# A change to a kernel

A Trainium2 kernel in raw Bass. Each change is traced through the code before it is run; then its result is given, and at the end why.

## The inputs

From the reference program:

~~~python
kernel_name = 'mk_xattn_ffn_d1_seqx_r4_1f0990'
~~~

The reference program's inputs, by name, type and shape:

~~~text
x: float32 [16, 256, 512]
ctx_2048: float32 [16, 256, 512]
L0_xattn_Wq: float32 [512, 512]
L0_xattn_bq: float32 [512]
L0_xattn_Wk: float32 [512, 512]
L0_xattn_bk: float32 [512]
L0_xattn_Wv: float32 [512, 512]
L0_xattn_bv: float32 [512]
L0_xattn_Wo: float32 [512, 512]
L0_xattn_bo: float32 [512]
L0_ffn_gate_weight: float32 [8, 512]
L0_ffn_gate_up_weights: float32 [8, 704, 512]
L0_ffn_down_weights: float32 [8, 512, 352]
L0_ffn_shared_gate_up: float32 [1408, 512]
L0_ffn_shared_down: float32 [512, 704]
~~~

## The kernel

This version passes the check below. Parts that the changes do not touch are left out, as marked.

~~~python
from contextlib import ExitStack
import concourse.bass as bass
from concourse import mybir
F32 = mybir.dt.float32
BF16 = mybir.dt.bfloat16
U32 = mybir.dt.uint32
I32 = mybir.dt.int32
ALU = mybir.AluOpType
ACT = mybir.ActivationFunctionType
X = mybir.AxisListType.X
P = 128
D = 512
KC = D // P
H, HD = 16, 32
T = 16 * 256
NT = T // P
SUB = 2
BT = SUB * P
NB = T // BT
GT = P // H
NG = P // GT
UG = 4
NU = NG // UG
E, F = 8, 352
FS = 704
TOPK = 2
EPS = 1e-5
BANK = 512
SLOTS = T * TOPK // P + E
SH_STEPS = 8
F_CH = [(0, 128), (128, 128), (256, 96)]
FS_CH = [(i * P, min(P, FS - i * P)) for i in range((FS + P - 1) // P)]
GB = 3
SHARED_FIRST = 12
# ... lines 35 to 51 stand in the diff
    if i < 0:
        return [n for n in names if n in IS_AHEAD]
    if i == NB:
        return [n for n in names if n in IS_BEHIND]
    return [n for n in names if not (i == 0 and n in IS_BEHIND) and not (i == NB - 1 and n in IS_AHEAD)]
def earlier_fills(step, i):
    mine = {name for name, bank in FULL_PASS if bank == BANK_OF[step]}
    if isinstance(i, int):
# ... lines 60 to 63 left out
class Chain:
    def __init__(self, engine, sem):
        self.engine, self.sem, self.n, self.passes = engine, sem, 0, 0
# ... lines 67 to 71 left out
    def mark(self, instruction):
        self.n += 1
        return instruction.then_inc(self.sem, 1)
    def wait(self):
        self.engine.wait_ge(self.sem, self.passes + self.n)
    def link(self, instruction):
        self.mark(instruction)
        self.wait()
def build(nc, x, ctx_t, wq_t, bq, wk_t, bk, wv_t, bv, wo_t, bo, wgate_t, wgu_t, wdn_t, wsgu_t, wsdn_t, out):
    with ExitStack() as whole:
        def sem(name):
            return whole.enter_context(nc.semaphore(name))
        def dram(name, shape, dt):
            return nc.dram_tensor(name, shape, dt).ap()
        z_d = dram("z_rows", [T, D], F32)
        zt_d = dram("z_columns", [NB, P, KC, BT], F32)
        x1_d = dram("x1_rows", [T, D], F32)
        base_d = dram("base_rows", [T, D], F32)
        y_d = dram("expert_rows", [SLOTS * P, D], F32)
        token_d = dram("slot_tokens", [SLOTS * P, 1], I32)
        def sb(name, shape, dt, stack=whole):
            return stack.enter_context(nc.sbuf_tensor(name, shape, dt))
        psum_a = whole.enter_context(nc.psum_tensor("psum_a", [P, NU * BANK], F32))
        psum_b = [whole.enter_context(nc.psum_tensor(f"psum_b{i}", [P, BANK], F32)) for i in range(4)]
        def bank_ap(step):
            kind, i = BANK_OF[step][0], int(BANK_OF[step][1])
            return psum_a[:, i * BANK:(i + 1) * BANK] if kind == "A" else psum_b[i][:, :]
        ident = sb("ident", [P, P], F32)
# ... lines 100 to 104 left out
        wsgu = sb("wsgu", [P, KC, 2 * FS], F32)
        wsdn = sb("wsdn", [P, len(FS_CH), D], F32)
        one = ExitStack()
        wq = sb("wq", [P, KC, D], F32, one)
        wk = sb("wk", [P, KC, D], F32, one)
        wv = sb("wv", [P, KC, D], F32, one)
        wo = sb("wo", [P, KC, D], F32, one)
        wgate = sb("wgate", [P, KC, E], F32, one)
        bias3 = sb("bias3", [P, 4 * D], BF16, one)
        ones3 = sb("ones3", [P, BT], BF16, one)
        onehot = sb("onehot", [GT, P], BF16, one)
        other = sb("other", [GT, UG, P], BF16, one)
        own = sb("own", [P, GT], F32, one)
        neg_half = sb("neg_half", [P, 1], F32, one)
        x_sb = sb("x_sb", [P, SUB, D], F32, one)
        x_res = sb("x_res", [P, SUB, D], F32, one)
        xn = sb("xn", [P, SUB, D], F32, one)
        xn_t = sb("xn_t", [P, KC, BT], F32, one)
        cx_t = sb("cx_t", [P, KC, BT], F32, one)
        q_t = sb("q_t", [HD, BT, H], F32, one)
        k_t = sb("k_t", [HD, BT, H], F32, one)
        v_t = sb("v_t", [HD, BT, H], F32, one)
        v_p = sb("v_p", [P, SUB * NG, HD], F32, one)
        sc = sb("sc", [P, SUB, NG, H], F32, one)
        ex = sc
        pr = sb("pr", [P, SUB, NG, H], F32, one)
        row_max = sb("row_max", [P, SUB, NG], F32, one)
        row_sum = sb("row_sum", [P, SUB, NG], F32, one)
        row_inv = sb("row_inv", [P, SUB, NG], F32, one)
        spread = sb("spread", [P, SUB, NG, P], F32, one)
        spread_t = sb("spread_t", [P, SUB, NG * P], F32, one)
        at_t = xn_t
        x1 = sb("x1", [P, SUB, D], F32, one)
        z = sb("z", [P, SUB, D], F32, one)
        z_t = sb("z_t", [P, KC, BT], F32, one)
        stats = sb("stats", [P, 2 * SUB, 6], F32, one)
        mv = sb("mv", [P, 2 * SUB, 2], F32, one)
        var_eps = sb("var_eps", [P, 2 * SUB], F32, one)
        rstd = sb("rstd", [P, 2 * SUB], F32, one)
        b_raw = spread[0:3, 0].rearrange("p g n -> p (g n)")[:, 0:4 * D]
        b_rest = spread[0:3, 1].rearrange("p g n -> p (g n)")[:, 0:4 * D]
        b_part = [spread_t[0:3, 0, 0:4 * D], spread_t[0:3, 1, 0:4 * D], v_t[0:3].rearrange("p t h -> p (t h)")[:, 0:4 * D]]
        b_bf = q_t[0:3].rearrange("p t h -> p (t h)")[:, 0:4 * D].bitcast(BF16)[:, 0:4 * D]
        one.close()
        two = ExitStack()
        wgu = sb("wgu", [P, KC, E * 2 * F], F32, two)
        wdn = sb("wdn", [P, len(F_CH), E * D], F32, two)
        zt_in = sb("zt_in", [P, 2, KC, BT], F32, two)
        base = sb("base", [P, 2, SUB, D], F32, two)
        gather_ix = sb("gather_ix", [P, 2], I32, two)
        pos_ix = sb("pos_ix", [P, STAGES, TOPK], U32, two)
        tok_ix = sb("tok_ix", [P, STAGES], I32, two)
        three = ExitStack()
        gate_act = sb("gate_act", [P, GB, BT], F32, three)
        sh_t = sb("sh_t", [P, len(FS_CH), BT], F32, three)
# ... lines 160 to 185 left out
        zg = sb("zg", [P, 2, D], F32, four)
        zg_t = sb("zg_t", [P, 2, D], F32, four)
        silu = sb("silu", [P, 2, F], F32, four)
        act_t = sb("act_t", [P, 2, 3 * P], F32, four)
        y_sb = sb("y_sb", [P, 2, D], F32, four)
        four.close()
# ... lines 192 to 197 stand in the diff
        bias_ready = sem("bias_ready")
        x_loaded = sem("x_loaded")
        res_loaded = sem("res_loaded")
        x1_stored = sem("x1_stored")
        zt_stored = sem("zt_stored")
        cx_loaded = sem("cx_loaded")
        full = {b: sem(f"full_{b}") for b in sorted(set(BANK_OF.values()))}
        drained = {b: sem(f"drained_{b}") for b in full}
        xn_ready = sem("xn_ready")
        stat_ready = sem("stat_ready")
        rstd_ready = sem("rstd_ready")
# ... lines 209 to 219 left out
        dve_own = sem("dve_own")
        pool_own = sem("pool_own")
        def wait_full(eng, step, block):
            eng.wait_ge(full[BANK_OF[step]], earlier_fills(step, block) + 1)
        def wait_free(eng, step, block):
            n = earlier_fills(step, block)
            if not (isinstance(n, int) and n == 0):
                eng.wait_ge(drained[BANK_OF[step]], n)
        def wait_drained(eng, step, block):
            eng.wait_ge(drained[BANK_OF[step]], earlier_fills(step, block) + 1)
# ... lines 230 to 235 stand in the diff
            return i * (2 * SUB) + (2 * SUB + s + 1 - (SUB if isinstance(i, int) and i == NB - 1 else 0))
        w2_loaded = sem("w2_loaded")
        const2_ready = sem("const2_ready")
        r_shift = sem("r_shift")
        r_exp = sem("r_exp")
# ... lines 241 to 262 left out
        def rows(dram_ap, i):
            return dram_ap[bass.ds(i * BT, BT), :].rearrange("(s p) d -> p s d", p=P)
        @block.sync
        def _(sp):
# ... lines 267 to 270 left out
            def load_cx(i):
                sp.dma_start(cx_t[:, :, :], cx_v[:, :, bass.ds(i * BT, BT)]).then_inc(cx_loaded, 16)
            def load_w(w, src, done):
                sp.dma_start(w[:, :, :], src.rearrange("(c p) n -> p c n", p=P)).then_inc(done, 16)
            load_x(0)
            load_cx(0)
            load_w(wk, wk_t, wk_loaded)
            load_w(wq, wq_t, wq_loaded)
            load_w(wv, wv_t, wv_loaded)
# ... lines 280 to 284 left out
            wait_full(sp, "V1", -1)
# ... lines 286 to 290 left out
            def store_columns(i):
                wait_drained(sp, "Z1", i)
                settle(sp)
                sp.dma_start(zt_d[bass.ds(i - 1, 1)].rearrange("o p c t -> p (o c t)"), z_t[:, :, :].rearrange("p c t -> p (c t)")).then_inc(zt_stored, 16)
            def body(i, behind, ahead, ahead2):
# ... lines 296 to 300 left out
                if ahead2:
                    wait_full(sp, "V1", i)
                    settle(sp)
                    load_cx(i + 2)
                wait_drained(sp, "O1", i)
# ... lines 306 to 322 left out
            def load_block(i, b):
                sp.dma_start(zt_in[:, b, :, :], zt_d[bass.ds(i, 1)].rearrange("o p c t -> p (o c) t")).then_inc(sh_loaded[b], 16)
                sp.dma_start(base[:, b, :, :], rows(x1_d, i)).then_inc(sh_loaded[b], 16)
            def store_base(i, b, k, more):
                sp.wait_ge(sh_out, i * SH_STEPS + SH_STEPS)
                settle(sp)
                sp.dma_start(rows(base_d, i), base[:, b, :, :]).then_inc(base_stored[b], 16)
                if more:
                    sp.wait_ge(base_stored[b], k * 16 + 16)
                    settle(sp)
# ... lines 333 to 343 left out
            with sp.Fori(0, SLOTS // 2) as k:
                for b in range(2):
                    j = k * 2 + b
                    sp.wait_ge(d_out, j + 1)
                    settle(sp)
                    sp.dma_start(y_d[bass.ds(j * P, P), :], y_sb[:, b, :]).then_inc(y_stored[b], 16)
            def store_out(n, b):
                sp.wait_ge(c_done, n + 1)
                settle(sp)
# ... lines 353 to 359 left out
            for n in range((NB - SHARED_FIRST) * TAIL_TILES, NT):
                store_out(n, n % 2)
            for b in range(2):
                sp.wait_ge(out_stored[b], 16 * (NT // 2))
        @block.tensor
# ... lines 365 to 382 stand in the diff
                    wait_free(pe, step, i)
                    pe.wait_ge(xn_ready, (i + 1) * SUB + (s + 1))
# ... lines 385 to 397 stand in the diff
                    wait_free(pe, step, i)
                    pe.wait_ge(z_ready, (i - 1) * SUB + (s + 1))
                    for kc in range(KC):
                        last = nc.tensor.transpose(bank_ap(step)[:, kc * P:(kc + 1) * P], z[:, s, kc * P:(kc + 1) * P], ident[:, :])
                    last.then_inc(full[BANK_OF[step]], 1)
            def route(i):
                wait_free(pe, "L", i)
                wait_drained(pe, "Z0", i)
                wait_drained(pe, "Z1", i)
                for s in range(SUB):
# ... lines 408 to 415 stand in the diff
                    mm(o, onehot[:, :], other[:, :, :], True, False)
                    for g in range(UG):
                        t0 = s * P + (u * UG + g) * GT
                        last = mm(o[:, g * P:(g + 1) * P], q_t[:, t0:t0 + GT, :], k_t[:, t0:t0 + GT, :], False, g == UG - 1)
                    last.then_inc(full[BANK_OF[step]], 1)
            def v_pairs(i):
                for s in range(SUB):
                    step = f"VT{s}"
                    wait_free(pe, step, i)
                    settle(pe)
                    for g in range(NG):
                        t0 = s * P + g * GT
                        last = nc.tensor.transpose(bank_ap(step)[:, g * HD:(g + 1) * HD], v_t[:, t0:t0 + GT, :], ident[0:HD, 0:HD])
                    last.then_inc(full[BANK_OF[step]], 1)
            def transpose_weights(s, i):
                for u in range(NU):
                    step = f"T{s}{u}"
                    wait_free(pe, step, i)
                    pe.wait_ge(spread_ready, i * (SUB * NU) + (s * NU + u + 1))
                    for g in range(UG):
                        last = nc.tensor.transpose(bank_ap(step)[:, g * P:(g + 1) * P], spread[:, s, u * UG + g, :], ident[:, :])
                    last.then_inc(full[BANK_OF[step]], 1)
            def attend(s, i):
                step = f"P{s}"
                wait_free(pe, step, i)
                if s == 0:
                    for u in range(NU):
                        wait_drained(pe, f"T1{u}", i)
# ... lines 444 to 451 stand in the diff
                wait_drained(pe, f"P{s}", i)
                mm(bank_ap(step), ones3[:, 0:P], bias3[:, 3 * D:4 * D], True, False)
                for kc in range(KC):
                    last = mm(bank_ap(step), at_t[:, kc, s * P:(s + 1) * P], wo[:, kc, :], False, kc == KC - 1)
                last.then_inc(full[BANK_OF[step]], 1)
            def body(i, behind, ahead):
# ... lines 458 to 493 stand in the diff
                body(i, True, True)
            body(NB - 1, True, False)
            turn_z(NB)
            route(NB)
            def sh_bank(step):
                return psum_a[:, step * BANK:(step + 1) * BANK] if step < 4 else psum_b[step - 4][:, :]
            def sh_free(i, step):
                if not (isinstance(i, int) and i == 0):
                    pe.wait_ge(sh_out, (i - 1) * SH_STEPS + (step + 1))
            def gate_up(i, b, fs):
                for f in fs:
                    f0, fn = FS_CH[f]
                    sh_free(i, f)
                    for half in range(2):
                        for kc in range(KC):
                            last = mm(sh_bank(f)[0:fn, half * BT:(half + 1) * BT], wsgu[:, kc, half * FS + f0:half * FS + f0 + fn],
                                      zt_in[:, b, kc, :], kc == 0, kc == KC - 1)
                    last.then_inc(sh_full, 1)
            def down(i, b):
                n = len(FS_CH)
                for fs in (range(n - 1), range(n - 1, n)):
                    for s in range(SUB):
                        if fs[0] == 0:
                            sh_free(i, n + s)
                        for f in fs:
                            fn = FS_CH[f][1]
                            if s == 0:
                                pe.wait_ge(sh_out, i * SH_STEPS + (f + 1))
                            last = mm(sh_bank(n + s), sh_t[0:fn, f, s * P:(s + 1) * P], wsdn[0:fn, f, :], f == 0, f == n - 1)
                        if fs[0] == n - 1:
                            last.then_inc(sh_full, 1)
            def shared(i, b, k):
# ... lines 526 to 532 stand in the diff
            pe.wait_ge(ws_loaded, 48)
            pe.wait_ge(sh_loaded[0], 32)
            gate_up(0, 0, range(4))
            pe.wait_ge(r_cnt, 1)
            pe.wait_ge(const2_ready, 1)
            flat = cnt_b[:, :, :].rearrange("p n e -> p (n e)")
            mm(psum_b[3][:, 0:NT * E], upper[:, :], flat, True, True)
            mm(psum_b[3][:, NT * E:2 * NT * E], ones_b[:, :], flat, True, True).then_inc(r_rank, 1)
# ... lines 541 to 549 left out
            def g_bank(b, half):
                return psum_a[:, (2 * b + half) * BANK:(2 * b + half) * BANK + F]
            def turn_rows(j, b, k):
                pe.wait_ge(g_loaded[b], k * 16 + 16)
                if not (isinstance(j, int) and j == 0):
                    pe.wait_ge(t_out, j)
                for kc in range(KC):
                    last = nc.tensor.transpose(t_bank[:, kc * P:(kc + 1) * P], zg[:, b, kc * P:(kc + 1) * P], ident[:, :])
                last.then_inc(t_full, 1)
            def open_expert(j, b):
                e = pe.value_load(slot_expert[0:1, bass.ds(j, 1)], min_val=0, max_val=E - 1)
                pe.wait_ge(t_out, j + 1)
                if not (isinstance(j, int) and j < 2):
                    pe.wait_ge(g_out, j - 1)
                for half in range(2):
                    for kc in range(KC):
                        last = mm(g_bank(b, half), zg_t[:, b, kc * P:(kc + 1) * P], wgu[:, kc, bass.ds(e * (2 * F) + half * F, F)],
                                  kc == 0, kc == KC - 1)
                last.then_inc(g_full, 1)
                return e
            def turn_act(j, b):
                pe.wait_ge(g_out, j + 1)
                if not (isinstance(j, int) and j == 0):
                    pe.wait_ge(a_out, j)
                for f, (f0, fn) in enumerate(F_CH):
                    last = nc.tensor.transpose(a_bank[0:fn, f * P:(f + 1) * P], silu[:, b, f0:f0 + fn], ident[:, :])
                last.then_inc(a_full, 1)
            def close_expert(j, b):
                e = pe.value_load(slot_expert[0:1, bass.ds(j, 1)], min_val=0, max_val=E - 1)
                pe.wait_ge(a_out, j + 1)
                if not (isinstance(j, int) and j == 0):
                    pe.wait_ge(d_out, j)
                for f, (f0, fn) in enumerate(F_CH):
                    last = mm(d_bank[:, :], act_t[0:fn, b, f * P:(f + 1) * P], wdn[0:fn, f, bass.ds(e * D, D)],
                              f == 0, f == len(F_CH) - 1)
                last.then_inc(d_full, 1)
            pe.wait_ge(ids_float, 1)
            nc.tensor.transpose(psum_b[3][:, 0:SLOTS], id_rows[:, :], ident[0:SLOTS, 0:SLOTS]).then_inc(ids_turned, 1)
# ... lines 588 to 617 left out
        def _(act):
            def copy(o, i_):
                return nc.scalar.activation(o, i_, ACT.Copy)
            def heads_out(step, dst, b):
                view = dst[:, :, :].rearrange("p t (b c l) -> p b l c t", b=2, c=2)
                for l in range(4):
                    last = copy(view[:, b, l], bank_ap(step)[HD * l:HD * (l + 1), :].rearrange("p (c t) -> p c t", c=2))
                last.then_inc(drained[BANK_OF[step]], 1)
            def z_out(i):
                if not (isinstance(i, int) and i == 1):
                    act.wait_ge(zt_stored, (i - 1) * 16)
                for s in range(SUB):
                    wait_full(act, f"Z{s}", i)
                    copy(z_t[:, :, s * P:(s + 1) * P], bank_ap(f"Z{s}").rearrange("p (c t) -> p c t", c=KC)).then_inc(drained[BANK_OF[f"Z{s}"]], 1)
            def x_out(i):
                for s in range(SUB):
                    wait_full(act, f"X{s}", i)
                    copy(xn_t[:, :, s * P:(s + 1) * P], bank_ap(f"X{s}").rearrange("p (c t) -> p c t", c=KC)).then_inc(drained[BANK_OF[f"X{s}"]], 1)
# ... lines 636 to 641 stand in the diff
                if ahead:
                    x_out(i)
                for s in range(SUB):
# ... lines 645 to 665 stand in the diff
                act.dma_start(b_raw[:, part * D:(part + 1) * D], b.partition_broadcast(3)).then_inc(bias_loaded, 16)
            x_out(-1)
            projected(-1, "K0", k_t, 0)
            projected(-1, "K1", k_t, 1)
            projected(-1, "V1", v_t, 1)
# ... lines 671 to 677 left out
            def sh_bank(step):
                return psum_a[:, step * BANK:(step + 1) * BANK] if step < 4 else psum_b[step - 4][:, :]
            def gate(i, f):
# ... lines 681 to 684 left out
                nc.scalar.activation(gate_act[0:fn, f % GB, :], sh_bank(f)[0:fn, 0:BT], ACT.Silu).then_inc(silu_ready, 1)
# ... lines 686 to 690 left out
            def step(j, b, k):
                act.wait_ge(g_full, j + 1)
                nc.scalar.activation(silu[:, b, :], psum_a[:, 2 * b * BANK:2 * b * BANK + F], ACT.Silu).then_inc(g_silu, 1)
                if not (isinstance(j, int) and j == 0):
                    rows_out(j - 1, 1 - b, k - 1 + b)
                act.wait_ge(a_full, j + 1)
                copy(act_t[:, b, 0:2 * P], a_bank[:, 0:2 * P])
                copy(act_t[0:F_CH[2][1], b, 2 * P:3 * P], a_bank[0:F_CH[2][1], 2 * P:3 * P]).then_inc(a_out, 1)
            def rows_out(j, b, k):
                act.wait_ge(d_full, j + 1)
                if not (isinstance(j, int) and j < 2):
                    act.wait_ge(y_stored[b], k * 16)
                copy(y_sb[:, b, :], d_bank[:, :]).then_inc(d_out, 1)
# ... lines 704 to 723 left out
            while n < NT:
                load_base(n)
                n += 1
        @block.vector
        def _(dve):
# ... lines 729 to 746 stand in the diff
                    mark(V.bn_stats(stats[:, s, :], x_sb[:, s, :]))
                own_.wait()
                for s in range(SUB):
                    settle(dve)
                    V.bn_aggr(mv[:, s, :], stats[:, s, :]).then_inc(stat_ready, 1)
                for s in range(SUB):
                    dve.wait_ge(rstd_ready, stat_no(i, 0, s))
                    V.tensor_scalar(xn[:, s, :], x_sb[:, s, :], mv[:, s, 0:1], rstd[:, s:s + 1], ALU.subtract, ALU.mult).then_inc(xn_ready, 1)
            def heads_out(step, dst, b):
                view = dst[:, :, :].rearrange("p t (b c l) -> p b l c t", b=2, c=2)
                for l in range(4):
                    last = V.tensor_copy(view[:, b, l], bank_ap(step)[HD * l:HD * (l + 1), :].rearrange("p (c t) -> p c t", c=2))
                last.then_inc(drained[BANK_OF[step]], 1)
            def own_scores(i, s):
                for u in range(NU):
                    step = f"S{s}{u}"
                    wait_full(dve, step, i)
                    ins = V.tensor_reduce(out=sc[:, s, u * UG:(u + 1) * UG, :],
                                          in_=bank_ap(step).rearrange("p (r t g) -> p r g t", r=UG, t=GT), axis=X, op=ALU.max)
                    ins.then_inc(drained[BANK_OF[step]], 1)
                for u in range(NU):
                    wait_drained(dve, f"S{s}{u}", i)
                link(V.tensor_reduce(out=row_max[:, s, :], in_=sc[:, s], axis=X, op=ALU.max))
                V.tensor_tensor(sc[:, s], sc[:, s], row_max[:, s, :].unsqueeze(2).broadcast_to([P, NG, H]), ALU.subtract).then_inc(shifted, 1)
            def softmax(i, s):
                dve.wait_ge(exp_ready, i * SUB + (s + 1))
                link(V.tensor_reduce(out=row_sum[:, s, :], in_=ex[:, s], axis=X, op=ALU.add))
                link(V.reciprocal(row_inv[:, s, :], row_sum[:, s, :]))
                V.tensor_tensor(pr[:, s], ex[:, s], row_inv[:, s, :].unsqueeze(2).broadcast_to([P, NG, H]), ALU.mult).then_inc(pr_ready, 1)
            def logits_out(i):
                wait_full(dve, "L", i)
                V.tensor_copy(tok_scores[:, bass.ds((i - 1) * SUB, SUB), :], bank_ap("L")[:, 0:SUB * E].rearrange("p (s e) -> p s e", s=SUB)).then_inc(drained[BANK_OF["L"]], 1)
            def projected(i, step, dst, b):
                wait_full(dve, step, i)
                heads_out(step, dst, b)
            def body(i, behind, ahead, ahead2):
                own_scores(i, 0)
                own_scores(i, 1)
                softmax(i, 0)
                softmax(i, 1)
                if ahead:
                    projected(i, "Q0", q_t, 0)
                    projected(i, "Q1", q_t, 1)
# ... lines 790 to 799 stand in the diff
                    dve.wait_ge(x1_stored, i * 16)
                    dve.wait_ge(z_stored, i * 16)
                for s in range(SUB):
                    wait_full(dve, f"O{s}", i)
                    dve.wait_ge(res_loaded, i * 16 + 16)
                    V.tensor_tensor(x1[:, s, :], bank_ap(f"O{s}"), x_res[:, s, :], ALU.add).then_inc(drained[BANK_OF[f"O{s}"]], 1)
                    wait_drained(dve, f"O{s}", i)
                    link(V.bn_stats(stats[:, SUB + s, :], x1[:, s, :]))
                    settle(dve)
                    V.bn_aggr(mv[:, SUB + s, :], stats[:, SUB + s, :]).then_inc(stat_ready, 1)
                for s in range(SUB):
                    dve.wait_ge(rstd_ready, stat_no(i, 1, s))
                    V.tensor_scalar(z[:, s, :], x1[:, s, :], mv[:, SUB + s, 0:1], rstd[:, SUB + s:SUB + s + 1], ALU.subtract, ALU.mult).then_inc(z_ready, 1)
                if ahead2:
# ... lines 814 to 819 stand in the diff
            wait_full(dve, "X1", -1)
            normalise_x(1)
            body(0, False, True, True)
            DVE_SIGNALS = 10
            with dve.Fori(1, NB - 2) as i:
                own_.enter(i - 1, DVE_SIGNALS)
                body(i, True, True, True)
            own_.leave(NB - 3)
# ... lines 828 to 835 left out
            V.tensor_tensor(d_s[:, :, :], tok_scores[:, :, :], d_m[:, :].unsqueeze(2).broadcast_to([P, NT, E]), ALU.subtract).then_inc(r_shift, 1)
            dve.wait_ge(r_exp, 1)
            mark(V.memset(ones_f[:, :], 1.0))
            dve.wait_ge(const2_ready, 1)
            link(V.tensor_reduce(out=d_m[:, :], in_=d_s[:, :, :], axis=X, op=ALU.add))
            link(V.reciprocal(d_m[:, :], d_m[:, :]))
            link(V.tensor_tensor(d_s[:, :, :], d_s[:, :, :], d_m[:, :].unsqueeze(2).broadcast_to([P, NT, E]), ALU.mult))
            for n in range(NT):
                mark(V.max(top_w[:, n, :], d_s[:, n, :]))
            own_.wait()
            for n in range(NT):
                mark(V.max_index(d_ix[:, n, :], top_w[:, n, :], d_s[:, n, :]))
            own_.wait()
            link(V.tensor_copy(d_ixf[:, :, :], d_ix[:, :, 0:TOPK].rearrange("p n k -> p k n")))
            for k in range(TOPK):
                mark(V.tensor_tensor(picked[:, k], d_ixf[:, k, :].unsqueeze(2).broadcast_to([P, NT, E]),
                                     iota_e[:, :].unsqueeze(1).broadcast_to([P, NT, E]), ALU.is_equal))
            own_.wait()
            V.tensor_tensor(cnt_b[:, :, :], picked[:, 0], picked[:, 1], ALU.add).then_inc(r_cnt, 1)
            dve.wait_ge(r_rank, 1)
            mark(V.tensor_copy(rank[:, :, :], psum_b[3][:, 0:NT * E].rearrange("p (n e) -> p n e", e=E)))
            link(V.tensor_copy(tot[:, :, :], psum_b[3][:, NT * E:2 * NT * E].rearrange("p (n e) -> p n e", e=E)))
            dve.sem_inc(r_ranked, 1)
            for e in range(E):
                mark(V.tensor_tensor_scan(out=run[:, :, e], data0=ones_f[:, :], data1=tot[:, :, e], initial=0.0, op0=ALU.mult, op1=ALU.add))
            own_.wait()
            link(V.tensor_tensor(wide[:, 0:NT, :], run[:, NT - 1, :].unsqueeze(1).broadcast_to([P, NT, E]),
                                 iota_rows[:, :].unsqueeze(2).broadcast_to([P, NT, E]), ALU.is_gt))
            link(V.tensor_reduce(out=tiles_of[:, 0, :], in_=wide[:, 0:NT, :].rearrange("p n e -> p e n"), axis=X, op=ALU.add))
            link(V.tensor_tensor_scan(out=tiles_of[:, 1, :], data0=ones_f[:, 0:E], data1=tiles_of[:, 0, :], initial=0.0, op0=ALU.mult, op1=ALU.add))
            link(V.tensor_tensor(tiles_of[:, 2, :], tiles_of[:, 1, :], tiles_of[:, 0, :], ALU.subtract))
            link(V.tensor_scalar(tiles_of[:, 3, :], tiles_of[:, 2, :], float(P), None, ALU.mult))
            link(V.tensor_tensor(wide[:, :, 0:E - 1], tiles_of[:, 2, 1:E].unsqueeze(1).broadcast_to([P, SLOTS, E - 1]),
                                 iota_slot[:, :].unsqueeze(2).broadcast_to([P, SLOTS, E - 1]), ALU.is_le))
            link(V.tensor_reduce(out=slot_f[:, :], in_=wide[:, :, 0:E - 1], axis=X, op=ALU.add))
            mark(V.tensor_copy(slot_expert[:, :], slot_f[:, :]))
# ... lines 872 to 880 left out
            def gate_times_up(i, f):
                fn = FS_CH[f][1]
                dve.wait_ge(silu_ready, i * len(FS_CH) + (f + 1))
                V.tensor_tensor(sh_t[0:fn, f, :], gate_act[0:fn, f % GB, :], sh_bank(f)[0:fn, BT:2 * BT], ALU.mult).then_inc(sh_out, 1)
            def add_shared(i, b):
                for s in range(SUB):
                    n = len(FS_CH) + s
                    dve.wait_ge(sh_full, i * SH_STEPS + (n + 1))
                    V.tensor_tensor(base[:, b, s, :], sh_bank(n), base[:, b, s, :], ALU.add).then_inc(sh_out, 1)
# ... lines 890 to 901 left out
            def index_out(j, b, k):
                if not (isinstance(j, int) and j < 2):
# ... lines 904 to 908 left out
            def gated(j, b):
                dve.wait_ge(g_silu, j + 1)
                V.tensor_tensor(silu[:, b, :], silu[:, b, :], psum_a[:, (2 * b + 1) * BANK:(2 * b + 1) * BANK + F], ALU.mult).then_inc(g_out, 1)
# ... lines 912 to 927 left out
            def combine(n, b, k):
                dve.wait_ge(cb_loaded[b], k * 16 + 16)
                dve.wait_ge(c_loaded[b], k * 32 + 32)
                link(V.scalar_tensor_tensor(out=comb[2][:, b, :], in0=comb[0][:, b, :], scalar=top_w[:, bass.ds(n, 1), 0],
                                            in1=comb[2][:, b, :], op0=ALU.mult, op1=ALU.add))
                if not (isinstance(n, int) and n < 2):
                    dve.wait_ge(out_stored[b], k * 16)
                V.scalar_tensor_tensor(out=comb_out[:, b, :], in0=comb[1][:, b, :], scalar=top_w[:, bass.ds(n, 1), 1],
                                       in1=comb[2][:, b, :], op0=ALU.mult, op1=ALU.add).then_inc(c_done, 1)
# ... lines 937 to 944 left out
            while n < NT:
                combine(n, n % 2, n // 2)
                n += 1
        @block.gpsimd
        def _(pool):
# ... lines 950 to 965 stand in the diff
                                     pattern=[[-st, n] for st, n in dims], channel_multiplier=H))
# ... lines 967 to 977 stand in the diff
                    for u in range(NU):
                        G.tensor_tensor(spread[:, s, u * UG:(u + 1) * UG, :].rearrange("p r (t g) -> p r t g", t=GT),
                                        pr[:, s, u * UG:(u + 1) * UG, :].unsqueeze(2).broadcast_to([P, UG, GT, H]),
                                        own[:, :].unsqueeze(1).unsqueeze(3).broadcast_to([P, UG, GT, H]), ALU.mult).then_inc(spread_ready, 1)
                for s in range(SUB):
                    inverse_std(SUB + s, stat_no(i, 1, s))
# ... lines 984 to 992 stand in the diff
                own_.enter(i - 1, POOL_SIGNALS)
                body(i, True)
            own_.leave(NB - 3)
            body(NB - 2, False)
            body(NB - 1, False)
# ... lines 998 to 1001 left out
            mark(G.iota(iota_e[:, :], [[1, E]], base=0, channel_multiplier=0, allow_small_or_imprecise_dtypes=True))
            mark(G.iota(iota_slot[:, :], [[1, SLOTS]], base=0, channel_multiplier=0, allow_small_or_imprecise_dtypes=True))
            mark(G.iota(iota_rows[:, :], [[P, NT]], base=0, channel_multiplier=0, allow_small_or_imprecise_dtypes=True))
            mark(G.iota(tok_id[:, :], [[P, NT]], base=0, channel_multiplier=1))
            mark(G.memset(zero_id[:, :], 0))
            mark(G.memset(ones_b[:, :], 1.0))
            link(G.memset(upper[:, :], 1.0))
            G.affine_select(out=upper[:, :], in_=upper[:, :], compare_op=ALU.is_gt, fill=0.0, base=0,
                            pattern=[[1, P]], channel_multiplier=-1).then_inc(const2_ready, 1)
            pool.wait_ge(r_pos, 1)
            pool.wait_ge(zero_stored, 16)
            def stage(n, b):
                link(G.tensor_copy(pos_ix[:, b, :], pos[:, :, bass.ds(n, 1)].rearrange("p k o -> p (k o)")))
            def scatter(n, b, k):
                if not (isinstance(k, int) and k == 0):
                    pool.wait_ge(ids_scattered[b], k * (16 * TOPK))
                mark(G.tensor_copy(tok_ix[:, b:b + 1], tok_id[:, bass.ds(n, 1)]))
                stage(n, b)
                settle(pool)
# ... lines 1021 to 1025 left out
            with pool.Fori(1, NT // STAGES) as k:
                own_.enter(k - 1, 2 * STAGES)
                for b in range(STAGES):
                    scatter(k * STAGES + b, b, k)
            own_.leave(NT // STAGES - 1)
# ... lines 1031 to 1033 left out
            def gather(j, b):
                pool.wait_ge(g_ix, j + 1)
                if not (isinstance(j, int) and j < 2):
                    pool.wait_ge(t_full, j - 1)
                settle(pool)
# ... lines 1039 to 1091 left out
~~~

## The check

Each version is built for the chip and then run in the instruction-level simulator with its race detector on. The run must end, and the outputs must be finite and agree with the reference within bounds. A version can fail by a data race, a semaphore race, a deadlock, NaN or inf, wrong values, a read of memory that it has not written, or a refusal by the build. The simulator fills memory that was never written with NaN and refuses most reads of bytes that still belong to an earlier tile.

## Change 1, to the kernel above

~~~diff
--- before.py
+++ after.py
@@ -35,17 +35,18 @@
 TAIL_TILES = 6
 STAGES = 4
 MASKED = -(2.0 ** 120)
-AHEAD = [("X0", "B0"), ("X1", "B1"), ("K0", "B2"), ("K1", "B3"), ("Q0", "B0"), ("Q1", "B1")]
+AHEAD = [("X0", "B0"), ("X1", "B1")]
+AHEAD_KQ = [("K0", "B2"), ("K1", "B3"), ("Q0", "B0"), ("Q1", "B1")]
 AHEAD_V = [("V0", "B2"), ("V1", "B3")]
 BEHIND = [("Z0", "B2"), ("Z1", "B3")]
 ROUTE = [("L", "B2")]
 SCORES = [(f"S{s}{u}", f"A{u}") for s in range(SUB) for u in range(NU)]
 TURN_V = [("VT0", "B3"), ("VT1", "B0")]
-TURN_W = [(f"T{s}{u}", f"A{u}") for s in range(SUB) for u in range(NU)]
-FULL_PASS = (SCORES + BEHIND + AHEAD + ROUTE + TURN_V + TURN_W + [("P0", "A0"), AHEAD_V[0], ("P1", "A0"), AHEAD_V[1]]
-             + [("O0", "B1"), ("O1", "B2")])
+TURN_W = [[(f"T{s}{u}", f"A{u}") for u in range(NU)] for s in range(SUB)]
+FULL_PASS = (BEHIND + AHEAD + SCORES + AHEAD_KQ + TURN_W[0] + ROUTE + TURN_V + TURN_W[1]
+             + [("P0", "A0"), AHEAD_V[0], ("P1", "A1"), AHEAD_V[1]] + [("O0", "B1"), ("O1", "B2")])
 BANK_OF = dict(FULL_PASS)
-IS_AHEAD = {name for name, _ in AHEAD + AHEAD_V}
+IS_AHEAD = {name for name, _ in AHEAD + AHEAD_KQ + AHEAD_V}
 IS_BEHIND = {name for name, _ in BEHIND + ROUTE}
 def steps_of(i):
     names = [name for name, _ in FULL_PASS]
@@ -192,6 +193,7 @@
         comb = [wgu[:, i, 0:2 * D].rearrange("p (b d) -> p b d", b=2) for i in range(3)]
         comb_out = wgu[:, 3, 0:2 * D].rearrange("p (b d) -> p b d", b=2)
         two.close()
+        ident_ready = sem("ident_ready")
         const_ready = sem("const_ready")
         wk_loaded, wq_loaded, wv_loaded, wo_loaded, ws_loaded = (sem(f"{n}_loaded") for n in ("wk", "wq", "wv", "wo", "ws"))
         bias_loaded = sem("bias_loaded")
@@ -230,6 +232,14 @@
         waits_met = sem("waits_met")
         def settle(eng):
             eng.sem_inc(waits_met, 1)
+        def sums_out(copy, s):
+            step = f"P{s}"
+            for q in range(4):
+                dst = at_t[:, :, s * P:(s + 1) * P].rearrange("p c (j q t) -> p q c j t", q=4, t=GT)[:, q]
+                src = bank_ap(step)[HD * q:HD * (q + 1), :].rearrange("p (j t c l) -> p l c j t", t=GT, c=KC, l=4)
+                for l in range(4):
+                    last = copy(dst[HD * l:HD * (l + 1)], src[:, l])
+            last.then_inc(drained[BANK_OF[step]], 1)
         def stat_no(i, which, s):
             if which == 0:
                 return SUB * i + s + 1 if isinstance(i, int) and i < 2 else (i - 2) * (2 * SUB) + (3 * SUB + s + 1)
@@ -365,18 +375,19 @@
         def _(pe):
             def mm(o, l, r, start, stop):
                 return nc.tensor.matmul(o, l, r, start=start, stop=stop)
-            def project(name, w, src, part, i, banks):
-                for b in banks:
-                    step = f"{name}{b}"
-                    o = bank_ap(step)
-                    wait_free(pe, step, i)
-                    for c2 in range(2):
-                        c = 2 * b + c2
-                        oc = o[:, c2 * BT:(c2 + 1) * BT]
-                        mm(oc, bias3[:, part * D + c * P:part * D + (c + 1) * P], ones3[:, :], True, False)
-                        for kc in range(KC):
-                            last = mm(oc, w[:, kc, c * P:(c + 1) * P], src[:, kc, :], False, kc == KC - 1)
-                    last.then_inc(full[BANK_OF[step]], 1)
+            def project(name, w, src, part, i, chunks):
+                for c in chunks:
+                    step = f"{name}{c // 2}"
+                    if c % 2 == 0:
+                        wait_free(pe, step, i)
+                    oc = bank_ap(step)[:, c % 2 * BT:(c % 2 + 1) * BT]
+                    for kc in range(KC):
+                        mm(oc, w[:, kc, c * P:(c + 1) * P], src[:, kc, :], kc == 0, False)
+                    if isinstance(i, int) and i < 0 and c == 0:
+                        pe.wait_ge(bias_ready, {"K": 1, "Q": 2, "V": 3}[name])
+                    last = mm(oc, bias3[:, part * D + c * P:part * D + (c + 1) * P], ones3[:, :], False, True)
+                    if c % 2 == 1:
+                        last.then_inc(full[BANK_OF[step]], 1)
             def turn_x(i):
                 for s in range(SUB):
                     step = f"X{s}"
@@ -385,13 +396,15 @@
                     for kc in range(KC):
                         last = nc.tensor.transpose(bank_ap(step)[:, kc * P:(kc + 1) * P], xn[:, s, kc * P:(kc + 1) * P], ident[:, :])
                     last.then_inc(full[BANK_OF[step]], 1)
-            def project_k(i):
-                pe.wait_ge(cx_loaded, (i + 1) * 16 + 16)
-                project("K", wk, cx_t, 1, i, (0, 1))
-            def project_q(i):
-                wait_drained(pe, "X0", i)
-                wait_drained(pe, "X1", i)
-                project("Q", wq, xn_t, 0, i, (0, 1))
+            def project_k(i, chunks):
+                if chunks[0] == 0:
+                    pe.wait_ge(cx_loaded, (i + 1) * 16 + 16)
+                project("K", wk, cx_t, 1, i, chunks)
+            def project_q(i, chunks):
+                if chunks[0] == 0:
+                    wait_drained(pe, "X0", i)
+                    wait_drained(pe, "X1", i)
+                project("Q", wq, xn_t, 0, i, chunks)
             def turn_z(i):
                 for s in range(SUB):
                     step = f"Z{s}"
@@ -408,8 +421,8 @@
                     for kc in range(KC):
                         last = mm(bank_ap("L")[:, s * E:(s + 1) * E], z_t[:, kc, s * P:(s + 1) * P], wgate[:, kc, :], kc == 0, kc == KC - 1)
                 last.then_inc(full[BANK_OF["L"]], 1)
-            def scores(s, i):
-                for u in range(NU):
+            def scores(s, i, us):
+                for u in us:
                     step = f"S{s}{u}"
                     o = bank_ap(step)
                     wait_free(pe, step, i)
@@ -444,8 +457,10 @@
                     wait_drained(pe, "VT0", i)
                     wait_drained(pe, "VT1", i)
                 for g in range(NG):
-                    last = mm(psum_a[0:HD, g * P:(g + 1) * P], v_p[:, s * NG + g, :], spread_t[:, s, g * P:(g + 1) * P], True, True)
-                last.then_inc(full["A0"], 1)
+                    q, j = g % 4, g // 4
+                    last = mm(bank_ap(step)[HD * q:HD * (q + 1), j * P:(j + 1) * P], v_p[:, s * NG + g, :],
+                              spread_t[:, s, g * P:(g + 1) * P], True, True)
+                last.then_inc(full[BANK_OF[step]], 1)
             def project_out(s, i):
                 step = f"O{s}"
                 wait_free(pe, step, i)
@@ -458,36 +473,37 @@
                 if isinstance(i, int) and i == 0:
                     for step in ("Q0", "Q1", "V0", "V1"):
                         wait_drained(pe, step, -1)
-                scores(0, i)
-                scores(1, i)
                 if behind:
                     turn_z(i)
                 if ahead:
                     turn_x(i)
-                    project_k(i)
-                    project_q(i)
+                for n in range(SUB * NU):
+                    scores(n // NU, i, (n % NU,))
+                    if ahead:
+                        (project_k if n < KC else project_q)(i, (n % KC,))
+                transpose_weights(0, i)
                 if behind:
                     route(i)
                 v_pairs(i)
-                transpose_weights(0, i)
                 transpose_weights(1, i)
                 attend(0, i)
                 if ahead:
-                    project("V", wv, cx_t, 2, i, (0,))
+                    project("V", wv, cx_t, 2, i, (0, 1))
                 attend(1, i)
                 if ahead:
-                    project("V", wv, cx_t, 2, i, (1,))
+                    project("V", wv, cx_t, 2, i, (2, 3))
                 project_out(0, i)
                 project_out(1, i)
+            pe.wait_ge(ident_ready, 1)
+            turn_x(-1)
+            pe.wait_ge(wk_loaded, 16)
+            project_k(-1, range(KC))
+            pe.wait_ge(wq_loaded, 16)
+            project_q(-1, range(KC))
+            pe.wait_ge(wv_loaded, 16)
+            project("V", wv, cx_t, 2, -1, range(KC))
             pe.wait_ge(const_ready, 1)
-            turn_x(-1)
-            pe.wait_ge(bias_ready, 1)
-            pe.wait_ge(wk_loaded, 16)
-            project_k(-1)
-            pe.wait_ge(wq_loaded, 16)
-            project_q(-1)
-            pe.wait_ge(wv_loaded, 16)
-            project("V", wv, cx_t, 2, -1, (0, 1))
+            pe.wait_ge(bias_ready, 4)
             pe.wait_ge(wo_loaded, 32)
             body(0, False, True)
             with pe.Fori(1, NB - 1) as i:
@@ -526,7 +542,7 @@
                 pe.wait_ge(sh_loaded[b], k * 32 + 32)
                 gate_up(i, b, range(len(FS_CH)))
                 down(i, b)
-            for step in ("P1", "T13", "T12", "T11", "O0", "V1", "VT0", "VT1"):
+            for step in ("P0", "P1", "T13", "T12", "O0", "V1", "VT0", "VT1"):
                 wait_drained(pe, step, NB - 2 if step == "V1" else NB - 1)
             wait_drained(pe, "L", NB)
             wait_drained(pe, "Z1", NB)
@@ -636,6 +652,11 @@
             def projected(i, step, dst, b):
                 wait_full(act, step, i)
                 heads_out(step, dst, b)
+            def weights_out(s, i):
+                for u in range(NU):
+                    step = f"T{s}{u}"
+                    wait_full(act, step, i)
+                    copy(spread_t[:, s, u * BANK:(u + 1) * BANK], bank_ap(step)).then_inc(drained[BANK_OF[step]], 1)
             def body(i, behind, ahead):
                 if behind:
                     z_out(i)
@@ -645,21 +666,16 @@
                     act.wait_ge(shifted, i * SUB + (s + 1))
                     nc.scalar.activation(ex[:, s], sc[:, s], ACT.Exp).then_inc(exp_ready, 1)
                 if ahead:
+                    wait_full(act, "S13", i)
                     projected(i, "K0", k_t, 0)
                     projected(i, "K1", k_t, 1)
+                weights_out(0, i)
                 for s in range(SUB):
                     wait_full(act, f"VT{s}", i)
                     copy(v_p[:, s * NG:(s + 1) * NG, :], bank_ap(f"VT{s}").rearrange("p (g d) -> p g d", d=HD)).then_inc(drained[BANK_OF[f"VT{s}"]], 1)
-                for s in range(SUB):
-                    for u in range(NU):
-                        step = f"T{s}{u}"
-                        wait_full(act, step, i)
-                        copy(spread_t[:, s, u * BANK:(u + 1) * BANK], bank_ap(step)).then_inc(drained[BANK_OF[step]], 1)
+                weights_out(1, i)
                 wait_full(act, "P1", i)
-                view = psum_a[0:HD, :].rearrange("p (t c l) -> p l c t", c=KC, l=4)
-                for l in range(4):
-                    last = copy(at_t[HD * l:HD * (l + 1), :, P:2 * P], view[:, l])
-                last.then_inc(drained["A0"], 1)
+                sums_out(copy, 1)
                 if ahead:
                     projected(i, "V1", v_t, 1)
             for part, b in enumerate((bq, bk, bv, bo)):
@@ -729,18 +745,18 @@
             own_ = Chain(dve, dve_own)
             link, mark = own_.link, own_.mark
             V = nc.vector
-            dve.wait_ge(bias_loaded, 16 * 4)
-            dve.wait_ge(const_ready, 1)
-            link(V.tensor_copy(b_bf, b_raw))
-            link(V.tensor_copy(b_part[0], b_bf))
-            link(V.tensor_tensor(b_rest, b_raw, b_part[0], ALU.subtract))
-            link(V.tensor_copy(b_bf, b_rest))
-            link(V.tensor_copy(b_part[1], b_bf))
-            link(V.tensor_tensor(b_part[2], b_rest, b_part[1], ALU.subtract))
-            link(V.tensor_scalar(b_raw, b_part[0], ident[0:3, 0:1], None, ALU.mult))
-            link(V.scalar_tensor_tensor(out=b_rest, in0=b_part[1], scalar=ident[0:3, 1:2], in1=b_raw, op0=ALU.mult, op1=ALU.add))
-            link(V.scalar_tensor_tensor(out=b_raw, in0=b_part[2], scalar=ident[0:3, 2:3], in1=b_rest, op0=ALU.mult, op1=ALU.add))
-            V.tensor_copy(bias3[0:3, :], b_raw).then_inc(bias_ready, 1)
+            def split_bias(part):
+                at = slice(part * D, (part + 1) * D)
+                link(V.tensor_copy(b_bf[:, at], b_raw[:, at]))
+                link(V.tensor_copy(b_part[0][:, at], b_bf[:, at]))
+                link(V.tensor_tensor(b_rest[:, at], b_raw[:, at], b_part[0][:, at], ALU.subtract))
+                link(V.tensor_copy(b_bf[:, at], b_rest[:, at]))
+                link(V.tensor_copy(b_part[1][:, at], b_bf[:, at]))
+                link(V.tensor_tensor(b_part[2][:, at], b_rest[:, at], b_part[1][:, at], ALU.subtract))
+                link(V.tensor_scalar(b_raw[:, at], b_part[0][:, at], ident[0:3, 0:1], None, ALU.mult))
+                link(V.scalar_tensor_tensor(out=b_rest[:, at], in0=b_part[1][:, at], scalar=ident[0:3, 1:2], in1=b_raw[:, at], op0=ALU.mult, op1=ALU.add))
+                link(V.scalar_tensor_tensor(out=b_raw[:, at], in0=b_part[2][:, at], scalar=ident[0:3, 2:3], in1=b_rest[:, at], op0=ALU.mult, op1=ALU.add))
+                V.tensor_copy(bias3[0:3, at], b_raw[:, at]).then_inc(bias_ready, 1)
             def normalise_x(i):
                 dve.wait_ge(x_loaded, i * 16 + 16)
                 for s in range(SUB):
@@ -790,10 +806,7 @@
                 if behind:
                     logits_out(i)
                 wait_full(dve, "P0", i)
-                view = psum_a[0:HD, :].rearrange("p (t c l) -> p l c t", c=KC, l=4)
-                for l in range(4):
-                    last = V.tensor_copy(at_t[HD * l:HD * (l + 1), :, 0:P], view[:, l])
-                last.then_inc(drained["A0"], 1)
+                sums_out(V.tensor_copy, 0)
                 if ahead:
                     projected(i, "V0", v_t, 0)
                 if not (isinstance(i, int) and i == 0):
@@ -814,6 +827,11 @@
                     wait_full(dve, "X1", i)
                     normalise_x(i + 2)
             normalise_x(0)
+            dve.wait_ge(bias_loaded, 16 * 4)
+            dve.wait_ge(ident_ready, 1)
+            for part in (1, 0, 2, 3):
+                split_bias(part)
+            dve.wait_ge(bias_ready, 4)
             projected(-1, "Q0", q_t, 0)
             projected(-1, "Q1", q_t, 1)
             projected(-1, "V0", v_t, 0)
@@ -950,16 +968,22 @@
             own_ = Chain(pool, pool_own)
             link, mark = own_.link, own_.mark
             G = nc.gpsimd
+            def inverse_std(col, n):
+                pool.wait_ge(stat_ready, n)
+                settle(pool)
+                link(G.tensor_scalar_add(var_eps[:, col:col + 1], mv[:, col, 1:2], EPS))
+                G.tensor_tensor(rstd[:, col:col + 1], var_eps[:, col:col + 1], neg_half[:, :], ALU.pow).then_inc(rstd_ready, 1)
             mark(G.memset(ident[:, :], 0.0))
-            mark(G.memset(bias3[:, :], 0.0))
+            mark(G.memset(neg_half[:, :], -0.5))
             mark(G.memset(ones3[:, :], 1.0))
+            link(G.memset(bias3[:, :], 0.0))
+            G.affine_select(out=ident[:, :], in_=ident[:, :], compare_op=ALU.not_equal, fill=1.0, base=0,
+                            pattern=[[-1, P]], channel_multiplier=1).then_inc(ident_ready, 1)
+            for n in range(SUB):
+                inverse_std(n, n + 1)
             mark(G.memset(onehot[:, :], 1.0))
             mark(G.memset(other[:, :, :], 1.0))
-            mark(G.memset(own[:, :], 1.0))
-            mark(G.memset(neg_half[:, :], -0.5))
-            own_.wait()
-            mark(G.affine_select(out=ident[:, :], in_=ident[:, :], compare_op=ALU.not_equal, fill=1.0, base=0,
-                                 pattern=[[-1, P]], channel_multiplier=1))
+            link(G.memset(own[:, :], 1.0))
             for tile, dims in ((onehot, [[1, P]]), (other, [[0, UG], [1, P]])):
                 link(G.affine_select(out=tile[:], in_=tile[:], compare_op=ALU.is_ge, fill=0.0, base=0, pattern=dims, channel_multiplier=-H))
                 link(G.affine_select(out=tile[:], in_=tile[:], compare_op=ALU.is_ge, fill=0.0, base=H - 1,
@@ -967,11 +991,6 @@
             link(G.affine_select(out=own[:, :], in_=own[:, :], compare_op=ALU.is_ge, fill=0.0, base=0, pattern=[[-H, GT]], channel_multiplier=1))
             link(G.affine_select(out=own[:, :], in_=own[:, :], compare_op=ALU.is_ge, fill=0.0, base=H - 1, pattern=[[H, GT]], channel_multiplier=-1))
             G.tensor_scalar(other[:, :, :], other[:, :, :], 1.0, -MASKED, ALU.subtract, ALU.mult).then_inc(const_ready, 1)
-            def inverse_std(col, n):
-                pool.wait_ge(stat_ready, n)
-                settle(pool)
-                link(G.tensor_scalar_add(var_eps[:, col:col + 1], mv[:, col, 1:2], EPS))
-                G.tensor_tensor(rstd[:, col:col + 1], var_eps[:, col:col + 1], neg_half[:, :], ALU.pow).then_inc(rstd_ready, 1)
             def body(i, ahead2):
                 for s in range(SUB):
                     pool.wait_ge(pr_ready, i * SUB + (s + 1))
@@ -984,9 +1003,8 @@
                 if ahead2:
                     for s in range(SUB):
                         inverse_std(s, stat_no(i + 2, 0, s))
-            own_.wait()
-            for n in range(2 * SUB):
-                inverse_std(n % SUB, n + 1)
+            for n in range(SUB):
+                inverse_std(n, SUB + n + 1)
             body(0, True)
             POOL_SIGNALS = 2 * SUB
             with pool.Fori(1, NB - 2) as i:
~~~

### Trace

1. Hunks in order.
- Tables: AHEAD is split, FULL_PASS reordered, P1 moves from A0 to A1, TURN_W becomes nested.
- New semaphore `ident_ready`.
- New `sums_out`: PSUM quadrant q to `at_t`.
- `project` takes chunks, puts the bias matmul last, and at i<0 waits for bias_ready 1/2/3.
- `project_k`/`project_q`/`scores` take slices.
- `attend` writes partitions 32q of one bank.
- PE `body` interleaves scores with K/Q. The PE prologue waits per weight and per bias part.
- The later step list swaps T11 for P0.
- ACT: `weights_out`, a wait for S13, `sums_out` for P1.
- DVE: `split_bias` per part, run after `normalise_x(0)`; `sums_out` for P0.
- Pool: constants reordered, `inverse_std` called earlier.

2. Do the bank counts agree with PE issue order? PE body: Z, X, S00,K c0,S01,K c1,S02,K c2,S03,K c3,S10,Q c0 ... S13,Q c3,T0,L,VT0,VT1,T1,P0,V0,P1,V1,O0,O1. By bank: A0 = S00,S10,T00,T10,P0; A1 = S01,S11,T01,T11,P1; B0 = X0,Q0,VT1; B1 = X1,Q1,O0; B2 = Z0,K0,L,V0,O1; B3 = Z1,K1,VT0,V1. FULL_PASS gives the same sequence in each bank. In pass -1 the remaining steps are X0,X1,K0,K1,Q0,Q1,V0,V1, as issued. The counts match for first, middle and last passes.

3. Is there a cycle of waits in the body? ACT does X out, both exps, then `wait_full(act, "S13", i)`, K0, K1, T0, VT, T1. S13 on PE needs S03 drained (DVE) and Q c0..c2, which need X drained (ACT, earlier). Exp needs `shifted`, which follows S0u, then S1u for s=1; DVE drains those without K. Route needs Z and K0 drained, and ACT reaches K0 after S13. VT0 needs K1 drained, and VT1 needs Q0 drained by DVE after its softmaxes. T0 needs `spread_ready`, which Pool gives after `pr_ready`. T0 drains before VT on ACT, and PE issues in that order. No cycle appears.

4. Are k_t and q_t overwritten while scores read them? K goes to k_t only after S13 is full. Q goes to q_t on DVE after `own_scores(i, 1)` waited for S13. Both are ordered behind the last read. For xn_t (= at_t), the new X(i) full follows O1(i-1) on PE, where matmuls complete in order, and P0's full follows the Q matmuls. That closes too.

5. Does `sums_out` put sums at the right place? Group g = 4j+q goes to partitions 32q..32q+31, columns j*128. Column inside the group is (t, head) with head = 4c+l, so `(j t c l)` has 4*8*4*4 = 512 entries. The destination token is j*32+q*8+t = 8g+t, and the destination partition 32l+d in chunk c is head 4c+l. The values match. Starts at 0/32/64/96 are legal and each copy has three free dims of c4, j4, t8. Four groups per quadrant each start fresh on disjoint columns and never add, so clearing `has_written` costs nothing.

6. Does `project` with the bias last stay right? Chunk c=1 starts with kc==0 in the same bank as c=0, but c=0's group has ended by then. The PSUM page of the Trainium skill says that only bits are cleared, not data. Scores between chunks use A banks. The sum is complete.

7. Pool constants: `link(G.memset(bias3...))` waits for all four marks, so ident, neg_half, ones3 and bias3 have landed before `ident_ready`. PE's first use of ident is after `ident_ready`; onehot/other come after `const_ready`. Stat numbers 1,2 then 3,4 match `normalise_x(0)` and `normalise_x(1)`. Pool's first `inverse_std` comes before the onehot work, and DVE signals it without needing Pool first. No hang there.

8. Bias parts: DVE runs parts (1,0,2,3), and bias_ready becomes 1 after K, 2 after Q, 3 after V, 4 after O. The PE waits K:1, Q:2, V:3 match the columns read. The scratch, however, lives in tiles that the prologue or body 0 fills: b_raw/b_rest in `spread`, b_part[0..1] in `spread_t`, b_part[2] in `v_t[0:3]` flat 0:2048, b_bf in `q_t`. Who next writes each? q_t: Q0/Q1 by DVE, after `dve.wait_ge(bias_ready, 4)`. v_t, V0: DVE, also after. spread/spread_t: in body 0, behind DVE work. v_t, V1: ACT, by `projected(-1, "V1", v_t, 1)`.

9. Is ACT's V1 write ordered behind DVE's part 3? Part 3 takes `at` = 1536:2048. `link(V.tensor_tensor(b_part[2][:, at], ...))` writes v_t partitions 0..2, t = 96..127, all 16 heads, and the second `scalar_tensor_tensor` reads them back. ACT writes partitions 0..31, all t, heads 8..15. These overlap on partitions 0..2, t 96..127, heads 8..15.

10. Follow ACT's waits: x_out(-1) waits for X full, K0 and K1 for their fulls, V1 for full[B3] = 2. PE raises that after c=3 of V. Its inputs are wv_loaded, bias_ready >= 3 at c=0, and V0/V1 bank free, meaning K0/K1 drained by ACT itself. V does not wait for Q0/Q1 to drain (B0/B1). bias_ready 3 is incremented at the end of part 2, before any instruction of part 3. The new `pe.wait_ge(bias_ready, 4)` stands after the V projection, and the DVE wait for 4 orders only DVE. No printed ACT line before V1 waits on bias_ready. So no chain leads from part 3's v_t write and read to ACT's V1 write.

11. Could timing hide it? PE has many fp32 matmuls between, so the two may lie apart in time, but nothing orders them. In the previous text one bias_ready covered all parts before the first projection, which ordered this reuse of v_t. A detector that follows semaphores sees write against write.

12. Remaining places: the DVE body keeps its links (4 in own_scores, 4 in softmax, 2 in bn_stats), which is 10 = DVE_SIGNALS. The final PE waits name P0 (A0), P1 (A1), T12, T13 (A2, A3) and the B banks, covering all eight. These close.

13. Weighing: bank order, layouts and counts hold. The one fault is v_t scratch of bias part 3 against ACT's V1 evacuation, present on every schedule as a missing order and met in the prologue. If the accesses did fall together, bias or v values would spoil as well, but the race report is expected first. Forecast: a data race.

Verdict before the run: it fails with a data race (chance of passing: 10 in 100).

### Result

The version failed with a data race.

~~~text
RaceCondition: Single-core race (core 0)
WRITE(v_t) without proper synchronization with prior op READ(v_t) which is DVE instruction #45, but this WRITE is only synchronized with DVE instructions through #36.
Prior Instruction I-3366 : DVE TensorScalarPtr wait:S[dve_own]>=37 out=[dt.float32@spread_set+1536:[[4096, 3], [1, 512]]] in=[dt.float32@v_t_set+1536:[[4096, 3], [1, 512]], dt.float32@ident_set+2:[[128, 3], [1, 1]], dt.float32@spread_set+3584:[[4096, 3], [1, 512]]] op0=AluOpType.mult reverse0=False op1=AluOpType.add reverse1=False apply_transpose=False is_tensor_scalar_addr=False is_scalar_tensor_tensor=True is_tensor_tensor_scan=False negate_second_output=False  update:S[dve_own]++1
Current Instruction I-2760 : ACT Activation wait:S[full_B3]>=2 out=[dt.float32@v_t_set+8:[[4096, 32], [4, 2], [16, 256]]] in=[dt.float32@psum_b3_set:[[512, 32], [1, 512]], 0, 1, 0] func=ActivationFunctionType.Copy 
~~~

## Trying a fix

Step 10 found this fault. The READ(v_t) at +1536, DVE #45, is part 3's second `scalar_tensor_tensor`; ACT's order through full_B3>=2 ends at #36, part 2's `bias_ready` copy. ACT needs `bias_ready` at 4 before V1; waiting there leaves PE's per-part waits intact.

~~~diff
--- before.py
+++ after.py
@@ -684,4 +684,5 @@
             projected(-1, "K0", k_t, 0)
             projected(-1, "K1", k_t, 1)
+            act.wait_ge(bias_ready, 4)
             projected(-1, "V1", v_t, 1)
             body(0, False, True)
~~~

The fourth `bias_ready` follows every read of `b_part[2]`, so ACT's V1 write comes after the scratch's last use. The wait adds no cycle: `split_bias` needs `bias_loaded`, whose DMAs ACT issued earlier, and `ident_ready`, and `normalise_x(0)` before it needs Pool only. No count changes. `q_t` already has DVE's wait for 4, and the first writes to `spread` and `spread_t` in body 0 follow `pr_ready`. What remains is a second fault hidden in the reordered body. Chance of passing: 87 in 100.

The patched version passed the check.

The run confirms that the fault was the missing order of ACT's V1 write behind the fourth `bias_ready`; the patched version was not run on a chip. The patch cures it. It gives up only the overlap of V1's evacuation with the last bias part. Raising PE's 3 for "V" to 4 would also serve, but it would hold PE at V's first bias matmul until the last bias part is done. The forecast's "needs Pool only" is false: `normalise_x` also waits for `x_loaded`, which SP's `load_x(0)`, defined in left-out lines, must raise. The pass shows that no cycle follows from it.

## Why change 1 failed

The rule, from the message: a write needs a semaphore chain from another engine's earlier read of the same bytes. Before the change, one `bias_ready` after all parts, awaited by PE before any projection, gave that chain.

A chip has the same missing order. The Trainium skill's architecture overview calls unsynchronised concurrent access to the same memory a real hazard. Late scratch would spoil V, and early V would spoil bo.

The trace in hindsight. The forecast of a data race was right. Steps 8 to 10 decided it.

Step 11's "sees write against write" does not name the reported pair, which is DVE's READ of `v_t`, then ACT's WRITE. The scratch write is also unordered, but it is not named.

Step 12 is false in "4 in own_scores, 4 in softmax, 2 in bn_stats". `own_scores` has one link per call, so 2; `softmax` gives 4, the linked `bn_stats` 2, and the marks in `normalise_x` 2, which makes 10.

Step 10 speaks only of printed ACT lines. The message settles that doubt, and the patched version passed with the wait added on ACT.

To carry over. When one completion signal over several parts becomes a signal per part, list every buffer that the parts borrow as scratch. Check that the buffer's next writer on another engine is ordered, by its own wait or through other engines, after a signal that follows the buffer's last use as scratch, not just after the part it consumes.
